# A change to a kernel

A Trainium2 kernel in raw Bass. Each change is traced through the code before it is run; then its result is given, and at the end why.

## The inputs

From the reference program:

~~~python
kernel_name = 'mk_cond_resid_d4_seqx_r8_7f607d'
~~~

The reference program's inputs, by name, type and shape:

~~~text
x: float32 [128, 32, 128]
itok_B_0_2: int32 [128]
itok_Sx32_0_1023: int32 [32, 32]
condB_uprev: float32 [128]
itok_B_0_7: int32 [128]
itok_B_0_15: int32 [128]
mask_SxS_bk0: bool [32, 32]
mask_Sx32_bk1: bool [32, 32]
L0_cond_W1: float32 [128, 32]
L0_cond_b1: float32 [32]
L0_cond_v: float32 [32]
L1_cond_Wq: float32 [128, 128]
L1_cond_bq: float32 [128]
L1_cond_Wk: float32 [128, 128]
L1_cond_bk: float32 [128]
L1_cond_Wv: float32 [128, 128]
L1_cond_bv: float32 [128]
L1_cond_Wo: float32 [128, 128]
L1_cond_bo: float32 [128]
L2_cond_wi: float32 [512, 128]
L2_cond_wo: float32 [128, 512]
L2_cond_common_wi_a: float32 [16, 128]
L2_cond_common_wi_b: float32 [512, 16]
L2_cond_common_wo_a: float32 [16, 512]
L2_cond_common_wo_b: float32 [128, 16]
L2_cond_experts_wi_a: float32 [8, 16, 128]
L2_cond_experts_wi_b: float32 [8, 512, 16]
L2_cond_experts_wo_a: float32 [8, 16, 512]
L2_cond_experts_wo_b: float32 [8, 128, 16]
L3_cond_fc1_w: float32 [512, 128]
L3_cond_fc1_b: float32 [512]
L3_cond_fc2_w: float32 [96, 512]
L3_cond_fc2_b: float32 [96]
L3_cond_experts_w: float32 [16, 32, 512]
L3_cond_experts_b: float32 [16, 32]
~~~

## The kernel

This version passes the check below. Parts that the changes do not touch are left out, as marked.

~~~python
from contextlib import ExitStack
import concourse.bass as bass
from concourse import mybir
F32 = mybir.dt.float32
F32R = mybir.dt.float32r
I32 = mybir.dt.int32
U8 = mybir.dt.uint8
ALU = mybir.AluOpType
ACT = mybir.ActivationFunctionType
AX = mybir.AxisListType
P = 128
B = 128
S = 32
D = 128
Q4 = P // S
G = 4
TOK = G * P
NBLK = B * S // TOK
ROWS = G * Q4
TILES = B // Q4
A0 = 32
TH = 3
# ... lines 23 to 26 left out
F = 512
# ... lines 28 to 37 left out
C_SIGN, C_IOTA, C_U, C_HEAD, C_BQ, C_BK, C_FC1B, C_E2, C_E3, C_BO, C_BV, C_B1, C_V, C_IDENT, C_END = (
# ... lines 39 to 41 left out
W_EIA, W_EIB, W_EOB, W_FC1, W_EOA, W_I, W_O, W_END = (
    0, P, P + F, 2 * P + F, 2 * P + 2 * F, 2 * P + 3 * F, 2 * P + 4 * F, 2 * P + 5 * F)
N_EIA, N_EIB, N_FC1, N_I, N_END = 0, P, P + F, P + 2 * F, P + 3 * F
EARLY = W_END + R_END + I_END
DMA_ROWS = [r for r in range(ROWS) if r % Q4 != Q4 - 1]
def cond_resid_kernel(nc, xt, xn, ints, bools, cols, attn_w, rank_w, ffn_w, fc2t, e3t, out):
    with ExitStack() as ctx:
        def sb(name, shape, dt=F32):
            return ctx.enter_context(nc.sbuf_tensor(name, shape, dt))
        def bank(name):
            return ctx.enter_context(nc.psum_tensor(name, [P, 512], F32))
        def sem(name):
            return ctx.enter_context(nc.semaphore(name))
# ... lines 55 to 60 left out
        rwo = sb("rwo", [P, ROWS, FC, D])
        early = rwo[:, :, :, :].rearrange("p r c d -> p (r c d)")
        ffn_s = early[:, 0:W_END]
        rank_s = early[0:E3 + 1, W_END:W_END + R_END]
        intf = early[:, W_END + R_END:W_END + R_END + I_END]
        aT, bpair = (early[:, a:b] for a, b in ((EARLY, EARLY + F), (EARLY + F, EARLY + F + 2 * D)))
        bpair = bpair.rearrange("p (k d) -> p k d", k=2)
        ident = cols_s[:, C_IDENT:C_IDENT + P]
        scorer_s = sb("scorer_s", [P, 2])
# ... lines 70 to 73 left out
        ffn_p = parts("ffn", [P, N_END])
# ... lines 75 to 77 left out
        neg_c = sb("neg_c", [P, TILES])
        masked = sb("masked", [P, TILES, S])
        cnt = sb("cnt", [P, TILES])
# ... lines 81 to 86 left out
        lam = sb("lam", [P, TILES])
        sparse = sb("sparse", [P, TILES])
        dense = sb("dense", [P, TILES])
        bias = sb("bias", [P, TILES, S])
# ... lines 91 to 98 left out
        xT, xN = sb("xT", [D, TOK]), sb("xN", [P, G, D])
        th = sb("th", [P, P])
        l0s = sb("l0s", [P, G, S])
        l0e = sb("l0e", [P, G, S])
# ... lines 103 to 108 stand in the diff
        kb = sb("kb", [P, H4, TOK])
        vb = sb("vb", [P, G, H, Q4, DH + 1])
        sc = sb("sc", [P, 2, H, S])
        rmax = sb("rmax", [P, 2, H])
        ex = sb("ex", [P, 2, H, S])
        pt = sb("pt", [P, 2, H, S])
        rc = sb("rc", [P, 2, G, Q4])
        on = sb("on", [P, G, Q4, HG, DH])
        oT = sb("oT", [P, G, P])
        x2T = sb("x2T", [D, TOK])
        x2p = parts("x2", [D, TOK])
        lowm = sb("lowm", [P, TOK])
        lowp = parts("lowp", [P, TOK])
        outn = lowm[:, :].rearrange("p (g d) -> p g d", g=G)
        x3T = sb("x3T", [D, TOK])
        x3p = parts("x3", [D, TOK])
        x3b = sb("x3b", [D, TOK])
# ... lines 126 to 151 stand in the diff
        sub_sb, ex_sb, pt_sb, pv_ps = sem("sub_sb"), sem("ex_sb"), sem("pt_sb"), sem("pv_ps")
        rc_sb, on_sb, o_sb = sem("rc_sb"), sem("on_sb"), sem("o_sb")
        wo_ps, x2_sb, x2h_sb, x2l_sb = sem("wo_ps"), sem("x2_sb"), sem("x2h_sb"), sem("x2l_sb")
        low_ps, low_sb, lowl_sb = sem("low_ps"), sem("low_sb"), sem("lowl_sb")
        hid_ps, hid_sb, rwo_sb = sem("hid_ps"), sem("hid_sb"), [sem("rwo_sb%d" % g) for g in range(G)]
        aT_ps, aT_sb, bpair_sb, weff_ps, weff_sb = (
            sem("aT_ps"), sem("aT_sb"), sem("bpair_sb"), sem("weff_ps"), sem("weff_sb"))
        out_ps, outn_sb, outT_ps = sem("out_ps"), sem("outn_sb"), sem("outT_ps")
        x3_sb, x3b_sb, rwp_sb = sem("x3_sb"), sem("x3b_sb"), sem("rwp_sb")
        x3l_sb, x3t_ps, x3n_sb = sem("x3l_sb"), sem("x3t_ps"), sem("x3n_sb")
        g_ps, g_sb = sem("g_ps"), sem("g_sb")
        rw_sb, fin_ps, res_sb = sem("rw_sb"), sem("fin_ps"), sem("res_sb")
        def at(eng, s, value):
            if isinstance(value, int) and value <= 0:
                return
            eng.wait_ge(s, value)
        N_FFN, N_RW = 2, 1 + FC
        PREP_VEC = [0]
        def bias_steps(first, last):
            n = last - first
            def by_token(x):
                return x[:, :].unsqueeze(1).to_broadcast([P, n, S])
            def by_tile(x):
                return x[:, first:last].unsqueeze(2).to_broadcast([P, n, S])
            b, t = bias[:, first:last, :], btmp[:, first:last, :]
            return ((b, by_token(ltab), by_tile(sparse), ALU.mult),
                    (t, by_token(ntab), by_tile(dense), ALU.mult), (b, b, t, ALU.add))
        block = ctx.enter_context(nc.Block())
        @block.sync
        def _(sp):
            def load_xT(i):
                at(sp, x1_sb, i)
                sp.dma_start(xT[:, :], xt[i]).then_inc(ld_xT, 16)
            def load_xN(i):
                at(sp, pool_ps, i)
                sp.dma_start(xN[:, :, :], xn[i]).then_inc(ld_xN, 16)
            def load_x(i):
                load_xT(i)
                load_xN(i)
            def store(i):
                at(sp, res_sb, i + 1)
                sp.dma_start(out[i], o_s[:, :, :]).then_inc(st_out, 16)
# ... lines 194 to 199 stand in the diff
            for a, b in ((0, W_I), (W_I, W_END)):
                sp.dma_start(ffn_s[:, a:b], ffn_w[:, a:b]).then_inc(ld_ffn, 16)
            sp.dma_start(e3t_s[:, :, :, :], e3t).then_inc(ld_rw, 16)
            for c in range(FC):
                sp.dma_start(rw[:, :, c, 0:SHARED],
                             fc2t[:, c, :].unsqueeze(1).to_broadcast([P, ROWS, SHARED])).then_inc(ld_rw, 16)
            load_x(2)
            def gather(i):
                for r in DMA_ROWS:
                    if r % Q4 == 0:
                        at(sp, out_ps, G * (i - 1) + r // Q4 + 1)
                    e = sp.value_load(e2i[0:1, bass.ds(ROWS * i + r, 1)], min_val=0, max_val=E2 - 1)
                    sp.dma_start(rwo[:, r, :, :].rearrange("p c d -> p (c d)"),
                                 weff[:, bass.ds(e, 1), :, :].rearrange("p o c d -> p (o c d)")).then_inc(rwo_sb[r // Q4], 16)
            sp.wait_ge(ids_sb, IDS_END)
            sp.wait_ge(weff_sb, E2)
            sp.wait_ge(w_low, 3)
            gather(0)
            with sp.Fori(3, NBLK) as n:
# ... lines 219 to 226 left out
            sp.wait_ge(st_out, 16 * (NBLK + 1))
        @block.gpsimd
        def _(pool):
            ids_made = [0]
            def step(ins):
                ids_made[0] += 1
                ins.then_inc(ids_sb, 1)
                pool.wait_ge(ids_sb, ids_made[0])
            def wrap(col, width, n):
                x, t = intf[:, col:col + width], under[:, 0:width]
                step(pool.tensor_scalar(t, x, 0.0, float(n), ALU.is_lt, ALU.mult))
                step(pool.tensor_tensor(x, x, t, ALU.add))
                step(pool.tensor_scalar(x, x, 0.0, float(n - 1), ALU.max, ALU.min))
            def scorer_blocks():
                pool.memset(vblk[:, :], 0.0).then_inc(vblk_sb, 1)
                pool.wait_ge(vblk_sb, 1)
                pool.wait_ge(ld_scorer, 32)
                for q in range(Q4):
                    k = slice(S * q, S * q + S)
                    pool.tensor_copy(vblk[k, k], scorer_s[k, 1:2].to_broadcast([S, S])).then_inc(vblk_sb, 1)
                pool.wait_ge(vblk_sb, 1 + Q4)
            def indices():
                pool.wait_ge(ld_bools, 16)
                step(pool.tensor_copy(mk[:, :], bools_s[:, :].bitcast(U8)))
                pool.wait_ge(prep, P_INTS)
# ... lines 252 to 278 left out
            for q in range(Q4):
                pool.memset(vb[S * q:S * q + S, :, :, q, DH:DH + 1], 1.0).then_inc(prep_pool, 1)
            pool.wait_ge(prep_pool, 1 + Q4)
# ... lines 282 to 294 left out
            def expert_weights(i, part):
                if part == 0:
                    at(pool, fin_ps, i + 1)
                for r in range(Q4 * part, Q4 * part + Q4):
# ... lines 299 to 302 left out
            def out_weights(i):
                for g in range(G):
                    at(pool, out_ps, G * (i - 1) + g + 1)
                    row = Q4 * g + Q4 - 1
# ... lines 307 to 309 left out
            def weight_lows(to, first, width, n):
                at(pool, w_high, n)
                pool.tensor_tensor(ffn_p[1][:, to:to + width], ffn_s[:, first:first + width],
                                   ffn_p[0][:, to:to + width], ALU.subtract).then_inc(w_low, 1)
# ... lines 314 to 317 left out
            pool.wait_ge(bpair_sb, 2)
            pool.wait_ge(ld_ffn, 16 * N_FFN)
            pool.tensor_tensor(bpair[:, :, :], ffn_s[:, W_EOB:W_FC1].unsqueeze(1).to_broadcast([P, 2, D]),
                               emask[:, :].unsqueeze(2).to_broadcast([P, 2, D]), ALU.mult).then_inc(bpair_sb, 1)
# ... lines 322 to 345 stand in the diff
                subtract_max(n, 1)
                expert_weights(n - 1, 0)
                subtract_max(n, 2)
# ... lines 349 to 358 left out
                expert_weights(NBLK - 1, part)
            biased_x3(NBLK - 1)
        @block.scalar
# ... lines 362 to 369 stand in the diff
            def tanh(i):
                at(act, h_ps, i + 1)
                act.activation(th[:, :], pV[:, 0:P], ACT.Tanh, bias=scorer_s[:, 0:1]).then_inc(th_sb, 1)
# ... lines 373 to 378 stand in the diff
                act.activation(qT[:, :], pA1[:, :], ACT.Identity, bias=bqk[:, 0:1]).then_inc(q_sb, 1)
            def values(i):
                at(act, v_ps, i + 1)
                for q in range(Q4):
                    part = slice(S * q, S * q + S)
                    act.activation(vb[part, :, :, q, 0:DH].rearrange("p g h d -> p (g h) d"),
                                   pV[part, :].rearrange("p (n d) -> p n d", d=DH), ACT.Copy).then_inc(v_sb, 1)
            def exps(i, g):
                t = G * i + g
                at(act, sub_sb, t + 1)
                at(act, pt_sb, t - 1)
                act.activation(ex[:, g % 2, :, :], sc[:, g % 2, :, :], ACT.Exp).then_inc(ex_sb, 1)
            def relu(i, c):
                at(act, hid_ps, FC * i + c + 1)
                act.activation(hid[:, c, :], [pB1, pB2, pB0, pB1][c][:, :], ACT.Relu).then_inc(hid_sb, 1)
            def gelu(i, c):
                at(act, g_ps, FC * i + c + 1)
                act.activation(hT[:, c, :], GIN[c][:, :], ACT.Gelu,
                               bias=cols_s[:, C_FC1B + c:C_FC1B + c + 1]).then_inc(g_sb, 1)
            def out_rows(i):
                at(act, out_ps, G * (i + 1))
# ... lines 400 to 410 stand in the diff
                act.activation(x2p[0][:, :], x2T[:, :], ACT.Copy).then_inc(x2h_sb, 1)
            def table(n, function):
                at(act, tables, 2 * n - (2 if function is ACT.Exp else 1))
                act.activation(spare[:, :], cols_s[:, C_IOTA:C_IOTA + 1], function).then_inc(tables, 1)
            def weight_highs(to, first, width):
                act.activation(ffn_p[0][:, to:to + width], ffn_s[:, first:first + width], ACT.Copy).then_inc(w_high, 1)
            def token_major(i):
                at(act, x3t_ps, i + 1)
                act.activation(x3n[:, :], pB0[:, :], ACT.Copy).then_inc(x3n_sb, 1)
            def next_x():
                act.wait_ge(x1_sb, 1)
                act.dma_start(xT[:, :], xt[1]).then_inc(ld_xT, 16)
                act.wait_ge(pool_ps, 1)
                act.dma_start(xN[:, :, :], xn[1]).then_inc(ld_xN, 16)
            for hg in range(HG):
                k = slice(S * hg, S * hg + S)
                act.activation(bqk[k, :], cols_s[k, C_BQ:C_BK + HG].rearrange("p (b a) -> p a b", b=2)[:, hg, :],
                               ACT.Copy).then_inc(bqk_sb, 1)
# ... lines 429 to 434 stand in the diff
            act.wait_ge(bqk_sb, HG)
            queries(0)
            act.activation(spare[:, :], cols_s[:, C_IOTA:C_IOTA + 1], ACT.Exp).then_inc(prep_act, 1)
            act.wait_ge(prep_act, 3)
# ... lines 439 to 459 stand in the diff
            expert_out(1, 3)
            x2_high(0)
            def step_of(n, last, next_block=True):
                queries(n)
                table(n, ACT.Exp)
                if next_block:
                    tanh(n + 1)
                if last is not None:
                    token_major(last)
                if next_block:
                    l0_exps(n + 1)
                exps(n, 0)
                values(n)
                exps(n, 1)
                relu(n - 1, 0)
                relu(n - 1, 1)
                exps(n, 2)
                relu(n - 1, 2)
# ... lines 478 to 483 stand in the diff
                    gelu(n - 1, c)
            step_of(1, None)
            with act.Fori(2, NBLK - 1) as n:
# ... lines 487 to 496 left out
        def _(pe):
            mm = pe.matmul
            def keep_busy(n, ps, w):
                for _ in range(n):
                    mm(ps[:, :], w[:, 0:P], w[:, 0:TOK], start=True, stop=True)
            def scorer_in(i):
                at(pe, ld_xT, 16 * (i + 1))
                at(pe, x2_sb, i - 1)
                rows = xT[:, :].rearrange("p (g q s) -> p g q s", g=G, q=Q4)
                for q in range(Q4):
                    last = mm(pV[S * q:S * q + S, 0:P], w1_s[:, 0:A0], rows[:, :, q, :], start=True, stop=True)
                last.then_inc(h_ps, 1)
            def scorer_out(i):
                at(pe, th_sb, i + 1)
                at(pe, q_sb, i)
# ... lines 512 to 518 stand in the diff
                last.then_inc(pool_ps, 1)
            def project(i, ps, w, done):
                at(pe, x1_sb, i + 1)
                mm(ps[:, :], w[:, :], x1T[:, :], start=True, stop=True).then_inc(done, 1)
            def queries(i):
                project(i, pA1, wq_s, q_ps)
            def keys(i):
                project(i, pA0, wk_s, k_ps)
            def values(i):
                at(pe, th_sb, (1 if i == 0 else min(i + 2, NBLK)) if isinstance(i, int) else i + 2)
                for g in range(G):
                    last = mm(pV[:, P * g:P * g + P], x1T[:, P * g:P * g + P], wv_s[:, :], start=True, stop=True)
# ... lines 531 to 533 left out
            def scores(i, pair):
                if pair == 0:
                    at(pe, q_sb, i + 1)
                    at(pe, k_sb, i + 1)
                    at(pe, g_sb, FC * (i - 1))
                at(pe, sc_sb, HG * i + 2 * pair)
                pe.sem_inc(sc_begun, 1)
                last = [None, None]
                for g in range(G):
                    for q in range(Q4):
                        row = slice(P * g + S * q, P * g + S * q + S)
                        for u in range(2):
                            k = slice(S * (2 * pair + u), S * (2 * pair + u) + S)
                            last[u] = mm(by_head(pS[u])[S * q:S * q + S, :, g, :], qT[k, row], kb[k, :, row],
                                         start=True, stop=True)
                last[0].then_inc(sc_ps, 1)
                last[1].then_inc(sc_ps, 1)
            def weigh(i, hg):
                at(pe, pt_sb, HG * i + hg + 1)
                if hg == 0:
                    at(pe, v_sb, Q4 * (i + 1))
                if hg == 2:
                    at(pe, on_sb, HG * i + 2)
                w = Q4 * (DH + 1)
                for g in range(G):
                    for h4 in range(H4):
                        at_col = (hg % 2) * G * w + g * w
                        last = mm(pV[S * h4:S * h4 + S, at_col:at_col + w], pt[:, hg % 2, G * h4 + g, :],
                                  vb[:, g, H4 * hg + h4, :, :], start=True, stop=True)
                last.then_inc(pv_ps, 1)
            def attn_out(i):
                at(pe, o_sb, i + 1)
                mm(pV[:, :], wo_s[:, :], oT[:, :, :], start=True, stop=True).then_inc(wo_ps, 1)
            def parts3(ps, w, x, start, stop, low=None):
                mm(ps, w[0], x[0], start=start, stop=False)
                mm(ps, w[1], x[0], start=False, stop=False)
                if low is not None:
                    at(pe, *low)
                return mm(ps, w[0], x[1], start=False, stop=stop)
            def weight(first, c=0):
                return [w[:, first + P * c:first + P * c + P] for w in ffn_p]
# ... lines 575 to 578 left out
            HID = [pB1, pB2, pB0, pB1]
            def low(i):
                at(pe, x2h_sb, i + 1)
                at(pe, x3_sb, 2 * i - 1)
                parts3(pB0[:, :], weight(N_EIA), whole(x2p), True, True, (x2l_sb, i + 1)).then_inc(low_ps, 1)
            def hidden(i, c):
# ... lines 585 to 590 left out
                parts3(HID[c][:, :], weight(N_I, c), whole(x2p), True, False)
# ... lines 592 to 594 left out
            def out_rows(i):
                at(pe, hid_sb, FC * (i + 1))
                for g in range(G):
                    at(pe, rwo_sb[g], 16 * len(DMA_ROWS) // G * (i + 1))
                    at(pe, rwp_sb, G * i + g + 1)
                    for c in range(FC):
                        for q in range(Q4):
                            tok = slice(P * g + S * q, P * g + S * q + S)
                            last = mm(pB2[S * q:S * q + S, P * g:P * g + P], hid[:, c, tok],
                                      rwo[:, Q4 * g + q, c, :], start=(c == 0), stop=(c == FC - 1))
                    last.then_inc(out_ps, 1)
            def out_turn(i):
                at(pe, outn_sb, i + 1)
                for g in range(G):
                    last = pe.transpose(pB0[:, P * g:P * g + P], outn[:, g, :], ident[:, :])
# ... lines 610 to 618 stand in the diff
                if half == 0 and j == 0:
                    pe.wait_ge(prep, P_WO)
# ... lines 621 to 644 stand in the diff
            def fc1(i):
                at(pe, x3_sb, 2 * (i + 1))
                for c in range(FC - 1):
                    if c == 2:
                        at(pe, sc_sb, G * NBLK if isinstance(i, int) and i == NBLK - 1 else G * (i + 2))
                    high, low_part = weight(N_FC1, c)
                    mm(GIN[c][:, :], high, x3p[0][:, :], start=True, stop=False)
                    mm(GIN[c][:, :], low_part, x3p[0][:, :], start=False, stop=False)
                at(pe, x3l_sb, i + 1)
                for c in range(FC - 1):
                    mm(GIN[c][:, :], weight(N_FC1, c)[0], x3p[1][:, :], start=False, stop=True).then_inc(g_ps, 1)
                parts3(GIN[FC - 1][:, :], weight(N_FC1, FC - 1), whole(x3p), True, True).then_inc(g_ps, 1)
            def token_major(i):
                at(pe, x3b_sb, i + 1)
                at(pe, low_sb, 2 * NBLK if isinstance(i, int) and i == NBLK - 1 else 2 * (i + 2) - 1)
                for g in range(G):
                    last = pe.transpose(pB0[:, P * g:P * g + P], x3b[:, P * g:P * g + P], ident[:, :])
                last.then_inc(x3t_ps, 1)
            def final(i, g):
# ... lines 664 to 666 left out
                for c in range(FC):
                    for q in range(Q4):
                        tok = slice(P * g + S * q, P * g + S * q + S)
                        last = mm(pB2[S * q:S * q + S, P * g:P * g + P], hT[:, c, tok],
                                  rw[:, Q4 * g + q, c, :], start=(c == 0), stop=(c == FC - 1))
                if g == G - 1:
                    last.then_inc(fin_ps, 1)
            def factor(first, width):
                return rank_s[0:RANK, first:first + width]
            def prepare_wi():
                mm(pB0[:, :], factor(R_IA, D), factor(R_IB, F), start=True, stop=True).then_inc(prep_pe, 1)
            def prepare_wo():
                for c in range(FC):
                    last = mm(pB1[:, P * c:P * c + P], factor(R_OA + P * c, P), factor(R_OB, D), start=True, stop=True)
                last.then_inc(prep_pe, 1)
                mm(pB2[:, 0:1], wo_s[:, :], cols_s[:, C_BV:C_BV + 1], start=True, stop=True).then_inc(prep_pe, 1)
            def prepare_last_bias():
# ... lines 684 to 720 stand in the diff
            base_out(1, 0)
            base_out(1, 1)
# ... lines 723 to 735 stand in the diff
                    pe.wait_ge(w_low, 1)
                low(n - 1)
                queries(n)
                keys(n)
                if last is not None:
                    token_major(last)
                if next_block:
                    scorer_in(n + 1)
                if last is not None:
                    final(last, 0)
                    final(last, 1)
                else:
                    pe.wait_ge(w_low, 2)
                    hidden(n - 1, 0)
                    hidden_expert(n - 1, 0)
                if next_block:
                    scorer_out(n + 1)
                if last is not None:
                    final(last, 2)
                scores(n, 0)
                if last is not None:
                    final(last, 3)
                values(n)
                if last is not None:
                    hidden(n - 1, 0)
                    hidden_expert(n - 1, 0)
                scores(n, 1)
# ... lines 763 to 771 left out
                out_rows(n - 1)
                weigh(n, 3)
                if next_block:
                    pooling(n + 1)
                out_turn(n - 1)
                attn_out(n)
                if last is None:
                    pe.wait_ge(w_low, 3)
                fc1(n - 1)
            step_of(1, None)
            with pe.Fori(2, NBLK - 1) as n:
                step_of(n, n - 2)
            step_of(NBLK - 1, NBLK - 3, False)
            low(NBLK - 1)
# ... lines 786 to 791 left out
            keep_busy(2, pA0, ffn_p[0])
            out_rows(NBLK - 1)
            keep_busy(3, pA0, ffn_p[0])
            out_turn(NBLK - 1)
            keep_busy(4, pA0, ffn_p[0])
# ... lines 797 to 801 left out
        def _(dve):
            tt, ts, stt = dve.tensor_tensor, dve.tensor_scalar, dve.scalar_tensor_tensor
            def step(ins):
                PREP_VEC[0] += 1
                ins.then_inc(prep, 1)
                dve.wait_ge(prep, PREP_VEC[0])
            def prepare_pooling():
                dve.wait_ge(ld_ints, 16)
                step(dve.tensor_copy(intf[:, :], ints_s[:, :]))
                assert PREP_VEC[0] == P_INTS
# ... lines 812 to 818 stand in the diff
                step(tt(masked[:, first:last, :], cols_s[:, C_SIGN:C_SIGN + S].unsqueeze(1).to_broadcast([P, n, S]),
                        neg_c[:, first:last].unsqueeze(2).to_broadcast([P, n, S]), ALU.is_equal))
            def count_tokens(first, last):
# ... lines 822 to 831 stand in the diff
                step(ts(ztab[:, :], ntab[:, :], -0.5, -2 * NEG, ALU.add, ALU.mult))
                step(ts(ntab[:, :], mk[:, 0:S], -1.0, None, ALU.add))
            def prepare_bias():
                dve.wait_ge(prep_act, 2)
                dve.wait_ge(ids_sb, IDS_LAM)
# ... lines 837 to 843 stand in the diff
                w = ffn_s[:, first:first + F]
                step(stt(w, ps[:, :], ALPHA, w, ALU.mult, ALU.add))
            def prepare_biases():
                dve.wait_ge(prep_pe, 4)
                step(tt(bo_eff[:, :], pB2[:, 0:1], cols_s[:, C_BO:C_BO + 1], ALU.add))
                step(dve.tensor_copy(fbias[:, :], pB2[:, P:P + B]))
                assert PREP_VEC[0] == P_FBIAS
            def pool_weights(i, part):
                n = L0_STEPS * i
                if part == 0:
                    at(dve, s_ps, i + 1)
                    stt(l0s[:, :, :], masked[:, bass.ds(G * i, G), :], NEG,
                        pA1[:, 0:P].rearrange("p (g l) -> p g l", g=G), ALU.mult, ALU.add).then_inc(l0_step, 1)
                    at(dve, l0_step, n + 1)
                    dve.tensor_reduce(l0m[:, :], l0s[:, :, :], AX.X, ALU.max).then_inc(l0_step, 1)
                    at(dve, l0_step, n + 2)
                    tt(l0s[:, :, :], l0s[:, :, :], l0m[:, :].unsqueeze(2).to_broadcast([P, G, S]),
                       ALU.subtract).then_inc(l0_step, 1)
                    return
                at(dve, l0_exp, i + 1)
                dve.tensor_reduce(l0d[:, :], l0e[:, :, :], AX.X, ALU.add).then_inc(l0_step, 1)
                at(dve, l0_step, n + 4)
                tt(l0r[:, :], l0d[:, :], cnt[:, bass.ds(G * i, G)], ALU.mult).then_inc(l0_step, 1)
                at(dve, l0_step, n + 5)
                dve.reciprocal(l0c[:, :], l0r[:, :]).then_inc(l0_step, 1)
                at(dve, l0_step, n + 6)
# ... lines 870 to 878 stand in the diff
                tt(x1T[:, :], pA0[:, :], xT[:, :], ALU.add).then_inc(x1_sb, 1)
            def keys(i):
                at(dve, k_ps, i + 1)
                stt(kb[:, :, :], pA0[:, :].unsqueeze(1).to_broadcast([P, H4, TOK]), bqk[:, 1:2],
                    cols_s[:, C_HEAD:C_HEAD + H4].unsqueeze(2).to_broadcast([P, H4, TOK]),
                    ALU.add, ALU.mult).then_inc(k_sb, 1)
            def score_max(i, g):
                t = G * i + g
                at(dve, sc_ps, t + 1)
                at(dve, ex_sb, t - 1)
                stt(sc[:, g % 2, :, :].rearrange("p (h g) t -> p h (g t)", h=H4),
                    pS[g % 2][:, :].rearrange("p (h t) -> p h t", h=H4), SCALE,
                    bias[:, bass.ds(G * i, G), :].rearrange("p (o g) t -> p o (g t)", o=1).to_broadcast([P, H4, P]),
                    ALU.mult, ALU.add).then_inc(sc_sb, 1)
                at(dve, sc_sb, t + 1)
                dve.tensor_reduce(rmax[:, g % 2, :], sc[:, g % 2, :, :], AX.X, ALU.max).then_inc(mx_sb, 1)
            def turn(i, g):
                t = G * i + g
                at(dve, ex_sb, t + 1)
                at(dve, pv_ps, t - 1)
                dve.transpose(pt[:, g % 2, :, :], ex[:, g % 2, :, :]).then_inc(pt_sb, 1)
            def normalise(i, pair):
# ... lines 901 to 905 left out
                for u in range(2):
                    tt(on[:, :, :, 2 * pair + u, :],
                       sums[:, H * u:H * u + H, 0:DH].rearrange("p (g q) d -> p g q d", q=Q4),
                       rc[:, u, :, :].unsqueeze(3).to_broadcast([P, G, Q4, DH]), ALU.mult).then_inc(on_sb, 1)
# ... lines 910 to 916 left out
            def x2_low(i):
                at(dve, x2h_sb, i + 1)
                tt(x2p[1][:, :], x2T[:, :], x2p[0][:, :], ALU.subtract).then_inc(x2l_sb, 1)
# ... lines 920 to 923 left out
            def mask_low(i):
                at(dve, low_ps, i + 1)
                tt(by_row(lowm), by_row(pB0), rows_of(oh2, i), ALU.mult).then_inc(low_sb, 1)
# ... lines 927 to 929 left out
                tt(lowp[1][:, :], lowm[:, :], lowp[0][:, :], ALU.subtract).then_inc(lowl_sb, 1)
            def x3(i):
                at(dve, outT_ps, i + 1)
                tt(x3T[:, :], pB0[:, :], x2T[:, :], ALU.add).then_inc(x3_sb, 1)
# ... lines 934 to 936 left out
                tt(x3p[1][:, :], x3T[:, :], x3p[0][:, :], ALU.subtract).then_inc(x3l_sb, 1)
            def result(i):
# ... lines 939 to 941 left out
                tt(o_s[:, :, :].rearrange("p g d -> p (g d)"), pB2[:, :], x3n[:, :], ALU.add).then_inc(res_sb, 1)
            dve.memset(x2p[0][:, :].bitcast(F32), 1.0).then_inc(busy_sb, 1)
            dve.memset(poolP[:, :, :], 0.0).then_inc(busy_sb, 1)
            dve.wait_ge(busy_sb, 2)
# ... lines 946 to 975 stand in the diff
            def step_of(n, last, next_block=True):
                if last is not None:
                    x2_low(n - 1)
                if last is None:
                    dve.wait_ge(ids_sb, IDS_END)
                mask_low(n - 1)
# ... lines 982 to 989 stand in the diff
                    result(last)
                turn(n, 0)
                score_max(n, 2)
                turn(n, 1)
                score_max(n, 3)
                turn(n, 2)
# ... lines 996 to 1001 stand in the diff
                x2(n)
                if next_block:
                    x1(n + 1)
# ... lines 1005 to 1012 left out
            result(NBLK - 1)
IDS_IDX = 7
IDS_LAM = 11
# ... lines 1016 to 1026 stand in the diff
    from concourse.bass_utils import run_bass_kernel_spmd
    a = {k: np.asarray(v) for k, v in inputs.items()}
    def ca(x):
        return np.ascontiguousarray(x)
    def quads(x):
        return np.tile(x, (Q4, 1))
    def by_tile(x):
        return np.repeat(x.reshape(TILES, Q4).T, S, axis=0)
# ... lines 1035 to 1043 left out
    cols = np.zeros((P, C_END), np.float32)
    cols[:, C_SIGN:C_SIGN + S] = np.sign((p % S)[:, None] - np.arange(S)[None, :])
    cols[:, C_IOTA:C_IOTA + S] = np.arange(S)[None, :]
    cols[:, C_U:C_U + TILES] = by_tile(a["condB_uprev"])
    cols[:, C_HEAD:C_HEAD + H4] = ((p % S) // DH)[:, None] == np.arange(H4)[None, :]
    cols[:, C_BQ:C_BQ + HG] = quads(a["L1_cond_bq"].reshape(HG, S).T)
    cols[:, C_BK:C_BK + HG] = quads(a["L1_cond_bk"].reshape(HG, S).T)
    cols[:, C_FC1B:C_FC1B + FC] = a["L3_cond_fc1_b"].reshape(FC, P).T
    cols[:, C_E2] = p // (P // E2)
    cols[:, C_E3] = np.minimum(p, E3 - 1)
    cols[:, C_BO] = a["L1_cond_bo"]
    by_head = lambda w: w.reshape(HG, H4, DH, -1).transpose(1, 0, 2, 3).reshape(D, -1)
    cols[:, C_BV] = by_head(a["L1_cond_bv"])[:, 0]
    cols[0:TH * A0, C_B1] = np.tile(a["L0_cond_b1"], TH)
    cols[0:TH * A0, C_V:C_V + P] = np.tile(a["L0_cond_v"][:, None], (TH, P))
    cols[:, C_IDENT:C_END] = np.eye(P)
    attn_w = np.concatenate([np.tile(a["L0_cond_W1"], (1, TH)), a["L1_cond_Wq"].T, a["L1_cond_Wk"].T,
# ... lines 1061 to 1084 left out
    args = {}
    for name in arrays:
        arrays[name] = ca(arrays[name])
        args[name] = nc.dram_tensor(name + "_dram", arrays[name].shape, mybir.dt.from_np(arrays[name].dtype),
# ... lines 1089 to 1094 left out
~~~

## The check

Each version is built for the chip and then run in the instruction-level simulator with its race detector on. The run must end, and the outputs must be finite and agree with the reference within bounds. A version can fail by a data race, a semaphore race, a deadlock, NaN or inf, wrong values, a read of memory that it has not written, or a refusal by the build. The simulator fills memory that was never written with NaN and refuses most reads of bytes that still belong to an earlier tile.

## Change 1, to the kernel above

~~~diff
--- before.py
+++ after.py
@@ -103,6 +103,7 @@
         l0m, l0d, l0r = sb("l0m", [P, G]), sb("l0d", [P, G]), sb("l0r", [P, G])
         l0c = sb("l0c", [P, G])
         poolP = sb("poolP", [P, G, P])
+        poolT = sb("poolT", [P, G, S])
         x1T = sb("x1T", [D, TOK])
         bqk = sb("bqk", [P, 2])
         qT = sb("qT", [P, TOK])
@@ -126,26 +127,26 @@
         x3n = sb("x3n", [P, TOK])
         hT = sb("hT", [P, FC, TOK])
         hid = hT
-        btmp = hT[:, 0:2, :].rearrange("p c (r s) -> p (c r) s", s=S)
+        btmp = sb("btmp", [P, TILES, S])
         rw = sb("rw", [P, ROWS, FC, D])
         o_s = sb("o_s", [P, G, D])
         pA0, pA1, pS0, pS1, pV, pB0, pB1, pB2 = (
             bank(n) for n in ("pA0", "pA1", "pS0", "pS1", "pV", "pB0", "pB1", "pB2"))
         pS = [pS0, pS1]
         GIN = [pB1, pB2, pS0, pS1]
-        WOUT = [pB1, pA0, pB0, pB2]
+        WOUT = [[pB1, pA0, pB0, pB2], [pB1, pS0, pB0, pB2]]
         ld_cols, ld_ints, ld_bools, ld_scorer, ld_w1 = (
             sem("ld_cols"), sem("ld_ints"), sem("ld_bools"), sem("ld_scorer"), sem("ld_w1"))
         ld_attn, ld_rank, ld_ffn, ld_rw = sem("ld_attn"), sem("ld_rank"), sem("ld_ffn"), sem("ld_rw")
         ld_xT, ld_xN, st_out = sem("ld_xT"), sem("ld_xN"), sem("st_out")
         prep = sem("prep")
         w_high, w_low = sem("w_high"), sem("w_low")
-        bias_sb = sem("bias_sb")
         prep_act, prep_pe, prep_pool = sem("prep_act"), sem("prep_pe"), sem("prep_pool")
         ids_sb = sem("ids_sb")
         tables, vblk_sb, busy_sb = sem("tables"), sem("vblk_sb"), sem("busy_sb")
         h_ps, th_sb, s_ps = sem("h_ps"), sem("th_sb"), sem("s_ps")
-        l0_step, l0_exp, pool_ps, x1_sb = sem("l0_step"), sem("l0_exp"), sem("pool_ps"), sem("x1_sb")
+        l0_step, l0_exp, spread_sb, pool_ps, x1_sb = (
+            sem("l0_step"), sem("l0_exp"), sem("spread_sb"), sem("pool_ps"), sem("x1_sb"))
         q_ps, k_ps, v_ps = sem("q_ps"), sem("k_ps"), sem("v_ps")
         bqk_sb, q_sb, k_sb, v_sb = sem("bqk_sb"), sem("q_sb"), sem("k_sb"), sem("v_sb")
         sc_begun, sc_ps, sc_sb, mx_sb = sem("sc_begun"), sem("sc_ps"), sem("sc_sb"), sem("mx_sb")
@@ -194,6 +195,8 @@
             sp.sem_inc(st_out, 16)
             load_xT(0)
             sp.dma_start(attn_s[:, 0:A_Q], attn_w[:, 0:A_Q]).then_inc(ld_w1, 16)
+            for a, b in ((0, TH * A0), (TH * A0, P)):
+                sp.dma_start(scorer_s[a:b, :], cols[0:b - a, C_B1:C_V + 1]).then_inc(ld_scorer, 16)
             load_xN(0)
             sp.dma_start(attn_s[:, A_Q:A_END], attn_w[:, A_Q:A_END]).then_inc(ld_attn, 16)
             sp.dma_start(rank_s[:, :], rank_w).then_inc(ld_rank, 16)
@@ -322,24 +325,16 @@
             pool.wait_ge(bpair_sb, 3)
             subtract_max(0, 0)
             subtract_max(0, 1)
+            weight_lows(N_EIA, W_EIA, P + F, 1)
             subtract_max(0, 2)
+            weight_lows(N_FC1, W_FC1, F, 2)
             subtract_max(0, 3)
-            weight_lows(N_EIA, W_EIA, P + F, 1)
-            weight_lows(N_I, W_I, F, 2)
-            weight_lows(N_FC1, W_FC1, F, 3)
-            of_sparse, of_dense, both = bias_steps(G, TILES)
-            pool.wait_ge(prep, P_BIAS)
-            pool.tensor_tensor(*of_sparse).then_inc(bias_sb, 1)
-            pool.tensor_tensor(*of_dense).then_inc(bias_sb, 1)
-            pool.wait_ge(bias_sb, 2)
-            pool.tensor_tensor(*both).then_inc(bias_sb, 1)
+            weight_lows(N_I, W_I, F, 3)
             def step_of(n):
                 at(pool, x3b_sb, n - 1)
                 if isinstance(n, int) and n == 1:
                     pool.wait_ge(weff_sb, E2)
                 out_weights(n - 1)
-                if isinstance(n, int) and n == 1:
-                    pool.wait_ge(bias_sb, 3)
                 if isinstance(n, int) and n == 1:
                     pool.wait_ge(ld_rw, 16 * N_RW)
                 subtract_max(n, 0)
@@ -362,8 +357,6 @@
         def _(act):
             act.dma_start(ints_s[:, :], ints).then_inc(ld_ints, 16)
             act.dma_start(cols_s[:, :], cols).then_inc(ld_cols, 16)
-            for a, b in ((0, TH * A0), (TH * A0, P)):
-                act.dma_start(scorer_s[a:b, :], cols[0:b - a, C_B1:C_V + 1]).then_inc(ld_scorer, 16)
             act.dma_start(bools_s[:, :], bools).then_inc(ld_bools, 16)
             act.wait_ge(ld_cols, 16)
             act.activation(lam[:, :], cols_s[:, C_U:C_U + TILES], ACT.Exp, scale=-LAM_RATE).then_inc(prep_act, 1)
@@ -373,6 +366,12 @@
             def l0_exps(i):
                 at(act, l0_step, L0_STEPS * i + 3)
                 act.activation(l0e[:, :, :], l0s[:, :, :], ACT.Exp).then_inc(l0_exp, 1)
+            def spread_weights(i):
+                at(act, l0_step, L0_STEPS * (i + 1))
+                at(act, pool_ps, i)
+                for q in range(Q4):
+                    k = slice(S * q, S * q + S)
+                    act.activation(poolP[k, :, k], poolT[k, :, :], ACT.Copy).then_inc(spread_sb, 1)
             def queries(i):
                 at(act, q_ps, i + 1)
                 at(act, sc_ps, HG * i)
@@ -400,11 +399,11 @@
                 act.activation(outn[:, :, :].rearrange("p g d -> p (g d)"), pB2[:, :], ACT.Copy).then_inc(outn_sb, 1)
             def out_factor():
                 act.wait_ge(aT_ps, 1)
-                act.activation(aT[:, :], pB0[:, :], ACT.Copy).then_inc(aT_sb, 1)
+                act.activation(aT[:, :], pA1[:, :], ACT.Copy).then_inc(aT_sb, 1)
             def expert_out(half, j):
                 act.wait_ge(weff_ps, Q4 * half + j + 1)
                 act.activation(weff[:, 2 * j:2 * j + 2, 2 * half:2 * half + 2, :].rearrange("p k c d -> p c k d"),
-                               WOUT[j][:, :].rearrange("p (c k d) -> p c k d", c=2, k=2),
+                               WOUT[half][j][:, :].rearrange("p (c k d) -> p c k d", c=2, k=2),
                                ACT.Copy).then_inc(weff_sb, 1)
             def x2_high(i):
                 at(act, x2_sb, i + 1)
@@ -429,6 +428,8 @@
             act.wait_ge(ld_scorer, 32)
             tanh(0)
             l0_exps(0)
+            act.wait_ge(busy_sb, 2)
+            spread_weights(0)
             act.wait_ge(prep, P_COUNT)
             act.activation(ltab[:, :], ctab[:, :], ACT.Ln).then_inc(prep_act, 1)
             next_x()
@@ -439,21 +440,22 @@
             act.wait_ge(prep_pool, 1 + Q4)
             values(0)
             act.wait_ge(ld_ffn, 16 * N_FFN)
+            weight_highs(N_EIA, W_EIA, P + F)
             exps(0, 0)
+            weight_highs(N_FC1, W_FC1, F)
+            exps(0, 1)
             out_factor()
-            exps(0, 1)
             tanh(1)
-            weight_highs(N_EIA, W_EIA, P + F)
-            act.wait_ge(prep, P_PRODUCTS)
-            weight_highs(N_I, W_I, F)
             exps(0, 2)
-            weight_highs(N_FC1, W_FC1, F)
+            l0_exps(1)
             expert_out(0, 0)
             expert_out(0, 1)
             exps(0, 3)
             expert_out(0, 2)
             expert_out(0, 3)
-            l0_exps(1)
+            spread_weights(1)
+            act.wait_ge(prep, P_PRODUCTS)
+            weight_highs(N_I, W_I, F)
             expert_out(1, 0)
             expert_out(1, 1)
             expert_out(1, 2)
@@ -478,6 +480,8 @@
                 relu(n - 1, 3)
                 exps(n, 3)
                 table(n, ACT.Gelu)
+                if next_block:
+                    spread_weights(n + 1)
                 out_rows(n - 1)
                 x2_high(n)
                 for c in range(FC):
@@ -512,7 +516,7 @@
                 mm(pA1[:, 0:P], vblk[:, :], th[:, :], start=True, stop=True).then_inc(s_ps, 1)
             def pooling(i):
                 at(pe, ld_xN, 16 * (i + 1))
-                at(pe, l0_step, L0_STEPS * (i + 1))
+                at(pe, spread_sb, Q4 * (i + 1))
                 at(pe, k_sb, i)
                 for g in range(G):
                     last = mm(pA0[:, P * g:P * g + P], xN[:, g, :], poolP[:, g, :], start=True, stop=True)
@@ -610,9 +614,9 @@
                 last.then_inc(outT_ps, 1)
             def out_factor():
                 pe.wait_ge(ld_ffn, 16 * N_FFN)
-                pe.wait_ge(prep, P_PRODUCTS)
+                pe.wait_ge(q_sb, 1)
                 for c in range(FC):
-                    last = pe.transpose(pB0[:, P * c:P * c + P], ffn_s[:, W_EOA + P * c:W_EOA + P * c + P],
+                    last = pe.transpose(pA1[:, P * c:P * c + P], ffn_s[:, W_EOA + P * c:W_EOA + P * c + P],
                                         ident[:, :])
                 last.then_inc(aT_ps, 1)
             def base_out(half, j):
@@ -621,24 +625,27 @@
                 if half == 0 and j == 1:
                     pe.wait_ge(k_sb, 1)
                 if half == 0 and j == 2:
-                    pe.wait_ge(aT_sb, 1)
+                    pe.wait_ge(prep, P_PRODUCTS)
                 if half == 0 and j == 3:
                     pe.wait_ge(prep, P_FBIAS)
-                if half == 1:
+                if half == 1 and j == 1:
+                    pe.wait_ge(sc_sb, 3)
+                elif half == 1:
                     pe.wait_ge(weff_sb, j + 1)
                 first = 2 * half
                 base = ffn_s[:, W_O + P * first:W_O + P * first + 2 * P]
-                mm(WOUT[j][:, :], ident[:, :],
+                mm(WOUT[half][j][:, :], ident[:, :],
                    base.rearrange("p (c d) -> p c d", c=2).unsqueeze(2).to_broadcast([P, 2, 2, D]),
                    start=True, stop=False)
             def pairs_out(half):
                 if half == 0:
+                    pe.wait_ge(aT_sb, 1)
                     pe.wait_ge(bpair_sb, 3)
                 for c in range(2):
                     for j in range(Q4):
                         k = slice(S * j, S * j + S)
                         first = P * (2 * half + c)
-                        last = mm(WOUT[j][:, 2 * P * c:2 * P * c + 2 * P], aT[k, first:first + P],
+                        last = mm(WOUT[half][j][:, 2 * P * c:2 * P * c + 2 * P], aT[k, first:first + P],
                                   bpair[k, :, :], start=False, stop=(c == 1))
                         if c == 1:
                             last.then_inc(weff_ps, 1)
@@ -684,37 +691,39 @@
                 pe.wait_ge(ids_sb, IDS_END)
                 mm(pB2[:, P:P + B], rank_s[:, R_FB:R_END], oh3[:, :], start=True, stop=True).then_inc(prep_pe, 1)
             pe.wait_ge(busy_sb, 1)
-            keep_busy(8, pS0, x2p[0])
+            keep_busy(9, pS0, x2p[0])
             pe.wait_ge(ld_w1, 16)
             pe.sem_inc(fin_ps, 1)
             scorer_in(0)
-            keep_busy(1, pS0, x2p[0])
+            keep_busy(2, pS0, x2p[0])
             pe.wait_ge(vblk_sb, 1 + Q4)
             scorer_out(0)
-            keep_busy(6, pS0, x2p[0])
+            keep_busy(14, pS0, x2p[0])
             pooling(0)
+            keep_busy(2, pS0, x2p[0])
             pe.wait_ge(ld_attn, 16)
             keys(0)
             queries(0)
             values(0)
             pe.wait_ge(ld_rank, 16)
             pe.wait_ge(ld_cols, 16)
-            prepare_wi()
             prepare_wo()
             keep_busy(2, pS0, x2p[0])
             scores(0, 0)
+            prepare_wi()
             prepare_last_bias()
-            keep_busy(3, pA0, x2p[0])
+            keep_busy(4, pA0, x2p[0])
+            scores(0, 1)
             base_out(0, 0)
-            base_out(0, 1)
-            scores(0, 1)
             out_factor()
             pe.wait_ge(v_sb, Q4)
             scorer_in(1)
-            base_out(0, 2)
+            base_out(0, 1)
             pe.wait_ge(th_sb, 2)
             weigh(0, 0)
+            pe.wait_ge(aT_sb, 1)
             scorer_out(1)
+            base_out(0, 2)
             base_out(0, 3)
             pairs_out(0)
             weigh(0, 1)
@@ -723,13 +732,14 @@
             weigh(0, 2)
             base_out(1, 2)
             base_out(1, 3)
+            pairs_out(1)
+            pe.wait_ge(weff_sb, 2)
+            pooling(1)
             weigh(0, 3)
-            pairs_out(1)
+            pe.wait_ge(w_high, 1)
+            keep_busy(5, pA1, ffn_p[0])
             attn_out(0)
-            pe.wait_ge(w_high, 1)
-            keep_busy(2, pS0, ffn_p[0])
-            pe.wait_ge(weff_sb, Q4 + 2)
-            pooling(1)
+            keep_busy(4, pA1, ffn_p[0])
             def step_of(n, last, next_block=True):
                 if last is None:
                     pe.wait_ge(weff_sb, 2 * Q4)
@@ -812,7 +822,7 @@
                 step(ts(cnt[:, :], intf[:, I_TYPE:I_TYPE + TILES], 0.0, None, ALU.is_equal))
                 step(stt(neg_c[:, :], intf[:, I_TYPE:I_TYPE + TILES], 1.0, cnt[:, :], ALU.is_equal, ALU.subtract))
                 dve.wait_ge(ld_cols, 16)
-                mask_tokens(0, G)
+                mask_tokens(0, TILES)
                 count_tokens(0, G)
             def mask_tokens(first, last):
                 n = last - first
@@ -822,10 +832,11 @@
                 c = cnt[:, first:last]
                 step(dve.tensor_reduce(c, masked[:, first:last, :], AX.X, ALU.add))
                 step(ts(c, c, -1.0, float(S), ALU.mult, ALU.add))
-            def prepare_counts():
+            def prepare_hits():
                 dve.wait_ge(ids_sb, IDS_IDX)
                 step(tt(hits[:, :, :], idxm[:, :].unsqueeze(1).to_broadcast([P, S, S]),
                         cols_s[:, C_IOTA:C_IOTA + S].unsqueeze(2).to_broadcast([P, S, S]), ALU.is_equal))
+            def prepare_counts():
                 step(dve.tensor_reduce(ntab[:, :], hits[:, :, :], AX.X, ALU.add))
                 step(ts(ctab[:, :], ntab[:, :], 1.0, None, ALU.max))
                 assert PREP_VEC[0] == P_COUNT
@@ -837,7 +848,9 @@
                 step(tt(ltab[:, :], ltab[:, :], ztab[:, :], ALU.min))
                 for args in bias_steps(0, G):
                     step(tt(*args))
-                assert PREP_VEC[0] == P_BIAS
+            def later_bias(first, last):
+                for args in bias_steps(first, last):
+                    step(tt(*args))
             def prepare_product(first, ps, n):
                 dve.wait_ge(prep_pe, n)
                 dve.wait_ge(ld_ffn, 16 * N_FFN)
@@ -870,9 +883,8 @@
                 tt(l0e[:, :, :], l0e[:, :, :], l0c[:, :].unsqueeze(2).to_broadcast([P, G, S]),
                    ALU.mult).then_inc(l0_step, 1)
                 at(dve, l0_step, n + 7)
-                for q in range(Q4):
-                    k = slice(S * q, S * q + S)
-                    dve.transpose(poolP[k, :, k], l0e[k, :, :]).then_inc(l0_step, 1)
+                at(dve, spread_sb, Q4 * i)
+                dve.transpose(poolT[:, :, :], l0e[:, :, :]).then_inc(l0_step, 1)
             def x1(i):
                 at(dve, pool_ps, i + 1)
                 at(dve, x2_sb, i)
@@ -946,30 +958,31 @@
             prepare_pooling()
             pool_weights(0, 0)
             pool_weights(0, 1)
+            prepare_hits()
+            x1(0)
             prepare_counts()
-            x1(0)
             dve.wait_ge(bqk_sb, HG)
             keys(0)
             prepare_bias()
             score_max(0, 0)
             score_max(0, 1)
-            prepare_product(W_O, pB1, 2)
+            prepare_product(W_O, pB1, 1)
             assert PREP_VEC[0] == P_WO
-            prepare_product(W_I, pB0, 1)
+            turn(0, 0)
+            score_max(0, 2)
+            prepare_product(W_I, pB0, 3)
             assert PREP_VEC[0] == P_PRODUCTS
-            turn(0, 0)
             prepare_biases()
-            score_max(0, 2)
             turn(0, 1)
             score_max(0, 3)
-            mask_tokens(G, TILES)
             count_tokens(G, TILES)
+            pool_weights(1, 0)
             turn(0, 2)
             normalise(0, 0)
-            pool_weights(1, 0)
+            pool_weights(1, 1)
             turn(0, 3)
+            later_bias(G, 2 * G)
             normalise(0, 1)
-            pool_weights(1, 1)
             x2(0)
             x1(1)
             x2_low(0)
@@ -982,8 +995,6 @@
                 keys(n)
                 if next_block:
                     pool_weights(n + 1, 0)
-                if last is None:
-                    dve.wait_ge(bias_sb, 3)
                 score_max(n, 0)
                 score_max(n, 1)
                 if last is not None:
@@ -996,6 +1007,8 @@
                 normalise(n, 0)
                 if next_block:
                     pool_weights(n + 1, 1)
+                if last is None:
+                    later_bias(2 * G, TILES)
                 turn(n, 3)
                 normalise(n, 1)
                 x3(n - 1)
@@ -1016,11 +1029,10 @@
 IDS_END = 21
 P_INTS = 1
 P_COUNT = 9
-P_BIAS = 15
 P_WO = 16
 P_PRODUCTS = 17
 P_FBIAS = 19
-L0_STEPS = 11
+L0_STEPS = 8
 def kernel(**inputs):
     import numpy as np
     import concourse.bacc as bacc
~~~

### Trace

1. Hunks in order.
- New SBUF tile `poolT` [128,4,32]; `btmp` gets its own tile [128,32,32] instead of aliasing `hT`.
- `WOUT` is per half: half 0 [pB1,pA0,pB0,pB2], half 1 [pB1,pS0,pB0,pB2]. `bias_sb` goes, `spread_sb` comes.
- The `scorer_s` loads move from ACT to SP (`ld_scorer`).
- Pool: `weight_lows` reordered (EIA 1, FC1 2, I 3); bias block and `bias_sb` waits removed.
- ACT: new `spread_weights`; `out_factor` reads pA1; `expert_out` reads `WOUT[half][j]`; prologue reordered.
- PE: `pooling` waits on `spread_sb`; `out_factor` writes pA1; `base_out` and `pairs_out` waits changed; prologue reordered; new `keep_busy` on pS0 and pA1.
- DVE: `mask_tokens(0, TILES)`, `prepare_hits` split off, `later_bias`, one transpose into `poolT`, `prep_pe` thresholds, `L0_STEPS = 8`.

2. Counts. `prep`: intf 1, cnt 2, neg_c 3, mask 4, count 5-6, hits 7, counts 8-9, so `P_COUNT = 9` holds. Two more in `prepare_counts` give 11. The old `P_BIAS` was 15, so W_O is 16, W_I 17, biases 18-19, all matching. `l0_step` per block: 3 + 4 + one transpose = 8. `prep_pe` in the new PE order: `prepare_wo` gives 1 (pB1) and 2 (pB2), `prepare_wi` 3, `prepare_last_bias` 4. `prepare_product(W_O, pB1, 1)`, `(W_I, pB0, 3)` and `wait_ge(prep_pe, 4)` fit.

3. Pooling chain. The DVE transpose works in 32×32 blocks, so `poolT[k, g, :]` holds what went to `poolP[k, g, k]` before. Transpose i waits `spread_sb >= 4i`: the previous copies have read `poolT`. `spread_weights(i)` waits `l0_step >= 8(i+1)` and `pool_ps >= i`; `pooling(i)` waits `4(i+1)`. NBLK = 8: spreads 0 and 1 in the prologue, 2 to 7 in steps n = 1..6, total 32, which `pooling(7)` needs. `act.wait_ge(busy_sb, 2)` orders the zero memset first. In a step, ACT's spread(n+1) follows `exps(n, 3)`. DVE's `pool_weights(n+1, 1)` needs only `normalise(n, 0)`, fed by `weigh(n, 1)`, which PE issues before `out_rows(n-1)`. No cycle.

4. Meaning of `w_low`. `w_low >= 2` used to mean EIA and W_I lows; now it means EIA and FC1, and W_I is 3. PE's unchanged step 1 runs `pe.wait_ge(w_low, 2)`, then `hidden(0, 0)`, whose `parts3(HID[c], weight(N_I, c), ...)` reads `ffn_p[1][:, N_I:N_I+128]`. Is Pool's write `weight_lows(N_I, W_I, F, 3)` ordered before that by another path?
- The highs are covered: ACT's `weight_highs(N_I…)` precedes `expert_out(1, *)`, and PE waits `weff_sb >= 8`. That gives `w_high = 3`, which only lets Pool start.
- PE's waits between the start of step 1 and `hidden(0, 0)`: `weff_sb`, `w_low` 1, `x2h_sb`, `x2l_sb`, `x1_sb >= 2`, `ld_xT >= 48`, `x2_sb`, `w_low` 2.
- ACT and DVE get there through `subtract_max(0, 3)` at most, which Pool issues before the W_I lows.
- `ld_xT >= 48` comes from `load_x(2)`, issued on SP before `sp.wait_ge(w_low, 3)`.
- PE's own `pe.wait_ge(w_low, 3)` stands only before `fc1`.

Lines 585-590 inside `hidden` are left out. `hidden` serves every block, and the explicit `w_low` wait sits outside it. On the printed lines the Pool write and the PE read are unordered. In time, Pool's subtract of 512 columns starts right after the highs, while PE still needs four `expert_out` copies, `x2_high`, `low`, `queries` and `keys`. The write likely lands first, leaving an unordered pair, not an unwritten read.

5. pA1 in the prologue.
- `out_factor` writes after `q_sb >= 1`, so ACT's read of the queries is done.
- `scorer_out(1)` waits `aT_sb >= 1`.
- `keep_busy(5, pA1, …)` overwrites what `pool_weights(1, 0)` reads. `pooling(1)` precedes it and waits `spread_sb >= 8`, behind `l0_step >= 16`, so that read is complete.
- `keep_busy` reads `ffn_p[0][:, 0:512]`, inside the EIA highs, covered by `w_high >= 1`.

6. pS0 in half 1. `base_out(1, 1)` waits `sc_sb >= 3`: `score_max(0, 2)` has read pS[0]. `scores(1, 0)` later rewrites pS0; PE passed `weff_sb >= 8` by then, so `expert_out(1, 1)` has finished. The early `keep_busy` calls on pS0 meet no reader.

7. pA0. `base_out(0, 1)` waits `k_sb >= 1`. `keep_busy(4, pA0…)` follows `scores(0, 0)`, which waited on `k_sb`. `pooling(1)` waits `weff_sb >= 2`: `expert_out(0, 1)` has emptied pA0. Half 1 no longer uses pA0.

8. pB0, pB1, pB2. `base_out(0, 0)` waits `P_WO`, `(0, 2)` `P_PRODUCTS`, `(0, 3)` `P_FBIAS`; each covers DVE's read of that bank. Half 1 waits `weff_sb >= j+1` for j = 0, 2, 3. Each group owns a bank, opens with `start=True`, and nothing else writes it before `pairs_out`. `base_out(0, 0)` reads W_O after DVE's update at prep 16.

9. Deadlock walk of the prologue.
- PE's `base_out(0, 0)` needs prep 16; DVE gets there after `score_max(0, 1)` with `prep_pe >= 1`, both already issued.
- `scores(0, 1)` needs `sc_sb >= 2`, which needs only `scores(0, 0)`.
- ACT: `out_factor`, `tanh(1)`, `exps(0, 2)`. Pool's `subtract_max(0, 2)` needs `w_high >= 1`, given earlier.
- `l0_exps(1)` needs `l0_step >= 11`. DVE passes `turn(0, 1)`, `score_max(0, 3)` and `s_ps >= 2` first. `scorer_out(1)` needs `weigh(0, 0)` and `aT_sb`, both available.
- `exps(0, 3)` needs `subtract_max(0, 3)` behind `w_high >= 2`, given before `exps(0, 1)`.
- `spread_weights(1)` needs `l0_step >= 16`, behind `normalise(0, 0)`, which needs `weigh(0, 1)`; PE issues that after `pairs_out(0)`.
- `weigh(0, 2)` needs `on_sb >= 2`; `base_out(1, 3)` needs `weff_sb >= 4`, given before the spread.

Every wait can be met.

10. Bias. `later_bias(4, 8)` runs on DVE before `score_max(1, *)`, and `later_bias(8, 32)` in step 1 before block 2. Each `step` waits on its own `prep` increment. `ltab`, `ntab`, `sparse` and `dense` were ready for `bias_steps(0, G)` on the same engine. The removed Pool waits guarded Pool's bias writes and the `hT` alias, both gone. `cnt[:, 4:32]` is written before `pool_weights(1, 1)`.

11. Space and loads. Growth is 4096 + 512 bytes per partition. Several tile sizes are left out, so the total cannot be formed; `rw` and `rwo` take 32 KiB each and `weff`'s size is not printed. Both scorer DMAs on SP are awaited at the full 32.

12. Weighing. Counts, banks and wait chains close in steps 2, 3 and 5-10. One pair stays open: Pool's write of `ffn_p[1]` at `N_I` against the second matmul of `parts3` in `hidden(0, 0)`, guarded by `w_low >= 2` although that write now gives 3. The missing order holds on every schedule. A read of unwritten bytes would need an unlikely timing, and a refusal for space cannot be shown. The expected first failure is a data race reported in step 1.

Verdict before the run: it fails with a data race (chance of passing: 10 in 100).

### Result

The version failed with a data race.

~~~text
RaceCondition: Single-core race (core 0)
WRITE(rwo) without proper synchronization with prior op READ(rwo) which is Pool instruction #46, but this WRITE is only synchronized with Pool instructions through #45.
Prior Instruction I-1050 :  PL TensorTensor wait:S[w_high]>=3 out=[dt.float32r@ffn_l_set+1152:[[1664, 128], [1, 512]]] in=[dt.float32@rwo_set+1792:[[8192, 128], [1, 512]], dt.float32r@ffn_h_set+1152:[[1664, 128], [1, 512]]] op=AluOpType.subtract  update:S[w_low]++1
Current Instruction I-1061 :  PL TensorCopy out=[dt.float32@rwo_set+1536:[[8192, 128], [1, 512]]] in=[dt.float32@weff_set:R[Pool_tmp_1066][[4096, 128], [1, 512]]]  update:S[rwp_sb]++1
~~~

## Trying a fix

The prior instruction is `weight_lows(N_I, W_I, F, 3)`: Pool #46 reads `rwo` columns 1792 to 2303, since `ffn_s` aliases `rwo`. The current one is `out_weights(0)` writing row 3, columns 1536 to 2047, so 256 columns overlap. Pool has waited only for instructions through #45. Before the change, Pool's waits on `bias_sb`, raised by instructions after the lows, ordered this; removing them set the fault off. Pool must wait for `w_low >= 3` before `out_weights(0)`, beside its `weff_sb` wait, where the subtraction need not stall earlier work. The reordered lows leave the same missing count on PE, as step 4 found: `hidden(0, 0)` reads the `N_I` lows after `w_low >= 2`, which now covers only EIA and FC1. That wait must become 3.

~~~diff
--- before.py
+++ after.py
@@ -335,4 +335,5 @@
                 if isinstance(n, int) and n == 1:
                     pool.wait_ge(weff_sb, E2)
+                    pool.wait_ge(w_low, 3)
                 out_weights(n - 1)
                 if isinstance(n, int) and n == 1:
@@ -756,5 +757,5 @@
                     final(last, 1)
                 else:
-                    pe.wait_ge(w_low, 2)
+                    pe.wait_ge(w_low, 3)
                     hidden(n - 1, 0)
                     hidden_expert(n - 1, 0)
~~~

Count 3 on `w_low` marks completion of the last lows, so it orders both Pool's write of row 3 and PE's read of the `N_I` lows. No cycle arises: those lows need `w_high >= 3`, which ACT gives before `expert_out(1, 0)`, and `subtract_max(0, 3)` stands before them. No space or count changes. The remaining risk is another race that this early stop hid, in the reordered prologue or in a left-out line. Chance of passing: 80 in 100.

The patched version passed the check.

The pass confirms both orders together; neither hunk was tested alone, and the patched version was not run on a chip. It orders both pairs and gives up no part of the change. On a chip the Pool wait likely changes no result and only quiets the check; the PE wait makes an order that the printed lines lack. Whether `hidden` waits for these lows itself stands in left-out lines. The same Pool wait could stand right after `weight_lows(N_I, W_I, F, 3)`. On "Pool's waits on `bias_sb`": only `pool.wait_ge(bias_sb, 2)` stood before `out_weights(0)`; the wait for 3 came after it.

## Why change 1 failed

The message shows that queue order does not count in the check: a Pool compute instruction that only writes bytes which an earlier Pool compute instruction read, as here, needs a wait that covers that read, directly or through another engine, or an explicit drain. `pool.wait_ge(bias_sb, 2)` supplied it before the change.

For this pair likely only the checker objects (not run): both operands cover 128 partitions from 0, so each core reads and overwrites its own, and the Trainium skill, "GPSIMD Engine Reference", says a core starts the next instruction after finishing its share of the last. The PE read behind `pe.wait_ge(w_low, 2)` crosses engines and, on the printed lines, is unordered on a chip too.

The trace in hindsight. The verdict was right by kind, but the run reported another pair than the one that step 4 decided on, the write of the `N_I` lows against `hidden(0, 0)`. No message shows that pair; the patched version orders it with `pe.wait_ge(w_low, 3)`.

Step 10 is false: "The removed Pool waits guarded Pool's bias writes and the `hT` alias"; `pool.wait_ge(bias_sb, 2)` also ordered the lows' read of `rwo` before `out_weights(0)`. Step 12, "One pair stays open": at least two did. Step 3, "needs only `normalise(n, 0)`": it also waits on `l0_exp` and `spread_sb`. Step 9, `sc_sb >= 2` "needs only `scores(0, 0)`": DVE first passes `prepare_bias`, which waits on `prep_act` and `ids_sb`.

Step 3 placed `weigh(n, 1)` from left-out lines; step 4 rested on `hidden`'s unseen lines. The space doubt of step 11 is settled: the kernel built.

To carry over. When a block with a same-engine wait is removed from the Pool stream, or Pool instructions are reordered, list the aliased bytes that the last Pool instructions read (here `ffn_s` inside `rwo`). Check that a wait that covers their completion, directly or through another engine, or an explicit drain, still precedes the next Pool write to those columns. Where instructions that raise one semaphore are reordered, as with `w_low`, check for each wait on it which of them its count now covers.
